# A change to a kernel

A Trainium2 kernel in raw Bass. Each change is traced through the code before it is run; then its result is given, and at the end why.

## The inputs

From the reference program:

~~~python
kernel_name = 'mk_macaron_d1_jaxref_r4_7463c1'
~~~

The reference program's inputs, by name, type and shape:

~~~text
L0_attn_x: float32 [4, 1024, 256]
L0_attn_Wq: float32 [256, 256]
L0_attn_bq: float32 [256]
L0_attn_Wk: float32 [256, 256]
L0_attn_bk: float32 [256]
L0_attn_Wv: float32 [256, 256]
L0_attn_bv: float32 [256]
L0_attn_Wo: float32 [256, 256]
L0_attn_bo: float32 [256]
L0_attn_J_attn: float32 [16, 16, 16]
L0_attn_lambda_attn: float32 []
L0_ffn_Wg: float32 [256, 8]
L0_ffn_W_in: float32 [8, 256, 1024]
L0_ffn_W_out: float32 [8, 512, 256]
~~~

## The kernel

This version passes the check below. Parts that the changes do not touch are left out, as marked.

~~~python
from contextlib import ExitStack
import concourse.bass as bass
from concourse import mybir
F32 = mybir.dt.float32
F32R = mybir.dt.float32r
BF16 = mybir.dt.bfloat16
I32 = mybir.dt.int32
ALU = mybir.AluOpType
ACT = mybir.ActivationFunctionType
AX = mybir.AxisListType
P = 128
BATCH, SEQ, D = 4, 1024, 256
TOK = BATCH * SEQ
NT = TOK // P
KD = D // P
EXP, TOPK, FF = 8, 2, 512
# ... lines 17 to 22 left out
LN_EPS = 1e-5
CHUNKS = [(0, 512), (512, 512), (1024, 256)]
APART = 32
class Kit:
# ... lines 27 to 36 left out
    def sb(self, name, shape, dt=F32, ctx=None):
        return (ctx or self.ctx).enter_context(self.nc.sbuf_tensor(name, shape, dt))
# ... lines 39 to 49 left out
        for sems in [*self.kept.values(), self.passing]:
            for sem in sems:
                eng.sem_clear(sem)
    def sem(self, name):
        return self.ctx.enter_context(self.nc.semaphore(name))
    def sems(self, prefix, names):
        return [self.sem(f"{prefix}_{n}") for n in names.split()]
def chain(kit, eng, sem):
    def link(ins):
        kit.steps[sem] = kit.steps.get(sem, 0) + 1
        ins.then_inc(kit.step_sem(sem), 1)
        eng.wait_ge(kit.step_sem(sem), kit.steps[sem])
# ... lines 62 to 64 left out
    def link(ins):
        link.done += 1
        ins.then_inc(kit.step_sem(sem), 1)
        eng.wait_ge(kit.step_sem(sem), i * steps + (start + link.done))
    link.done = 0
# ... lines 70 to 72 left out
    kit.steps[sem] = kit.steps.get(sem, 0) + trips * steps
def constants(kit):
    nc = kit.nc
    c = {
        "ident": kit.sb("ident", [P, P]),
# ... lines 78 to 82 left out
        "lane": kit.sb("lane", [P, 1]),
# ... lines 84 to 90 stand in the diff
    return c
MASKED = -1e38
HEADS, HD = 16, 16
GH = 4
NG = HEADS // GH
# ... lines 96 to 99 left out
QC = 512
def tile_stats(nc, c, t):
    return nc.vector.bn_stats(c["stats"][:].rearrange("p t s -> p (t s)")[:, bass.ds(t * 6, 6)], c["x"][:, bass.ds(t * D, D)])
# ... lines 103 to 112 left out
def build_constants(kit, c, pool, link):
# ... lines 114 to 117 left out
        link(nc.gpsimd.memset(c[name][:], v))
# ... lines 119 to 126 stand in the diff
                                 fill=MASKED, base=0, pattern=[[-1, P]], channel_multiplier=1))
    link(nc.gpsimd.iota(c["rank_i"][:], pattern=[[-1, EXP]], base=EXP, channel_multiplier=0))
    link(nc.gpsimd.tensor_copy(c["rank"][:], c["rank_i"][:]))
    link(nc.gpsimd.affine_select(out=c["before_tile"][:], in_=c["before_tile"][:], compare_op=ALU.is_ge, fill=0.0,
                                 base=-1, pattern=[[1, NK]], channel_multiplier=-1))
    link(nc.gpsimd.iota(c["spots_i"][:], pattern=[[1, P]], base=0, channel_multiplier=0))
    link(nc.gpsimd.tensor_copy(c["spots"][:], c["spots_i"][:]))
    link(nc.gpsimd.iota(c["lane_i"][:], pattern=[[0, 1]], base=0, channel_multiplier=1))
    link(nc.gpsimd.tensor_copy(c["lane"][:], c["lane_i"][:]))
# ... lines 136 to 159 stand in the diff
    sb = lambda n, dt=F32: kit.sb(f"e{r}_{n}", [P, NIN + NOUT], dt, ctx)
    whole = lambda n: kit.sb(f"e{r}_{n}", [P, SLOTS], I32, ctx)
    held = {"raw": sb("w_raw"), "hi": [sb("w_hi0", F32R)], "lo": [sb("w_lo0", F32R)],
            "token": whole("token"), "sum_row": whole("sum_row"),
            "choice": [kit.sb(f"e{r}_choice{k}", [P, SLOTS], F32, ctx) for k in range(TOPK)]}
# ... lines 165 to 181 left out
def of_heads(o_dram):
    return o_dram.rearrange("g (j r) (a c) -> (g j) r a c", j=GH, a=2)
HEADS_K = P // HD
PER_LANE = HEADS_K * SEQ // P
def sums_of(o_dram, first):
    return of_heads(o_dram)[first:first + HEADS_K, HD, :, :].rearrange("h a (s c) -> h (a s) c", c=PER_LANE)
def inverses_of(inv_dram, first):
    return inv_dram[2 * first:2 * (first + HEADS_K), :].rearrange("r (s c) -> (r s) c", c=PER_LANE)
# ... lines 190 to 193 left out
def load_inverses(eng, inv, inv_dram, i, k, sem):
    b, half = divmod(i, SEQ // QC)
    heads = slice(b * HEADS + k * HEADS_K, b * HEADS + (k + 1) * HEADS_K)
    eng.dma_start(inv[:, k, :], inv_dram.rearrange("(h a) c -> h a c", a=2)[heads, half:half + 1, :]
                  .to_broadcast([HEADS_K, HD, QC])).then_inc(sem, 16)
def project_tile(pe, out, mean, wo, u):
    for k in range(KD):
        last = pe.matmul(out, mean[:, k, u * P:(u + 1) * P], wo[:, k, :], start=(k == 0), stop=(k == KD - 1))
    return last
TAIL = NT - SEQ // P
IN_ATTENTION = TAIL - SEQ // P
def route(kit, c, r, x_dram, wg_dram, w_in_dram, w_out_dram, xn_dram, sum_dram, held, tail=None):
    nc, x, wg = kit.nc, c["x"], c["wg"]
    CH, G = 2, NT // 4
# ... lines 208 to 227 stand in the diff
        earlier = sb("earlier", [NK, NK, EXP], BF16)
        best, rk, slot, keep, column = (sb(n, [P, TOPK, NT]) for n in ("best", "rk", "slot", "keep", "column"))
# ... lines 230 to 233 left out
        tp = [ps(f"tp{u}", [P, KD, 4 * P]) for u in range(2)]
        lgT_ps = ps("lgT", [P, 512])
        lg_ps = [ps(f"lg{i}", [P, 512]) for i in range(CH)]
        rank_ps, list_ps = tp[0][:, 0, :], ps("list", [P, 512])
        tp = [tp[g % 2] for g in range(G)]
        lg = [a[:, 0:U * EXP].rearrange("p (t e) -> p t e", e=EXP) for a in lg_ps]
# ... lines 240 to 277 stand in the diff
                    sp.wait_ge(*normalized(q * 4 + 3))
                    sp.dma_start(xn_dram.rearrange("(t p) d -> p t d", p=P)[:, q * 4:(q + 1) * 4, 0:D],
                                 xn[:, q * 4 * D:(q + 1) * 4 * D].rearrange("p (t d) -> p t d", d=D)).then_inc(rows_out, 16)
# ... lines 281 to 288 left out
            def _(pool):
                link = chain(kit, pool, "pool_step")
# ... lines 291 to 300 stand in the diff
                pool.wait_ge(rows_out, 16 * (NT // 4))
# ... lines 302 to 304 left out
                    gather_slots(nc.gpsimd, held, xn_dram, 0, j)
# ... lines 306 to 361 stand in the diff
                    link(nc.vector.reduce_sum(den[:], prob[:], AX.X))
                    link(nc.vector.reciprocal(den[:], den[:]))
# ... lines 364 to 432 left out
                nc.vector.tensor_tensor(held["lo"][0][:], held["raw"][:], held["hi"][0][:].bitcast(F32),
                                        ALU.subtract).then_inc(w_rest, 1)
            @block.scalar
            def _(act):
# ... lines 437 to 458 stand in the diff
                        act.wait_ge(w_loaded, 32)
                    nc.scalar.copy(held["hi"][0][:, a:b], held["raw"][:, a:b]).then_inc(w_split, 1)
                def normalize(g):
                    for t in range(g * 4, g * 4 + 4):
                        nc.scalar.activation(xn[:, t * D:(t + 1) * D], x[:, t * D:(t + 1) * D], ACT.Identity,
                                             bias=shift[:, t:t + 1], scale=rstd[:, t:t + 1]).then_inc(normed_act, 1)
# ... lines 465 to 501 stand in the diff
# ... lines 502 to 508 left out
            def _(pe):
                pe.wait_ge(c["made"], 1)
                pe.wait_ge(c["wg_in"], 16)
                def transposes(g):
                    others = [z for z in range(g) if tp[z] is tp[g]]
                    if others:
                        pe.wait_ge(xnT_ready, others[-1] + 1)
                    for v in range(4):
                        t = g * 4 + v
                        pe.wait_ge(*normalized(t))
# ... lines 519 to 537 stand in the diff
                    mean_of = tail["mean_third"][v // PER_HALF] if half < 0 else tail["mean"][half]
                    if half >= 0:
                        pe.wait_ge(averaged, half + 1)
                    if v >= NY:
                        pe.wait_ge(y_read, v - NY + 1)
                    for z in range(2):
# ... lines 544 to 581 stand in the diff
# ... lines 582 to 600 left out
        sb = lambda n, s, dt=F32: kit.sb(f"e{r}_{n}", s, dt, ctx)
# ... lines 602 to 612 left out
        tp = ps("tp", [P, KD, 512])
# ... lines 614 to 793 left out
                def transposes(e, u, tile, ci):
                    c0, n = CHUNKS[ci]
                    pe.wait_ge(slots_in[u][ci], (tile + 1) * 16 * (n // P))
                    pe.wait_ge(s_lo_done, e * NC + ci + 1)
                    for j in range(n // P):
                        for k in range(KD):
                            at = (c0 // P + j) * ROW + k * P
                            last = nc.tensor.transpose(tp[:, k, j * P:(j + 1) * P], slots[u][:, at:at + P], c["ident"][:])
                    last.then_inc(s_tposed, 1)
# ... lines 803 to 856 left out
FIRST_LATER = SEQ // QC
ALL_HALVES = BATCH * SEQ // QC
def projections(kit, ctx, w):
    sb = lambda n, s, dt=F32: kit.sb(f"q_{n}", s, dt, ctx)
# ... lines 861 to 864 left out
# ... lines 865 to 871 stand in the diff
    proj["x_in"] = kit.sems("q_x_in", "0 1 2 3")
    return proj
# ... lines 874 to 907 left out
    for t, to, at, n in ((qp, 0, 0, 4 * HD), (qp, 4 * HD, 0, 2 * HD), (kp, 0, 4 * HD, 2 * HD), (kp, 2 * HD, 4 * HD, 4 * HD)):
# ... lines 909 to 915 left out
def project(kit, c, passing, proj, sum_dram, packs, v_dram, group, group_in):
    nc, x = kit.nc, c["x"]
    U = QC // P
# ... lines 919 to 926 stand in the diff
        full = {n: [sb(f"{n}{u}", [P, QC]) for u in range(KD)] for n in ("q", "tq", "t", "k", "tk")}
        tq_hi, tq_lo = ([proj[n], sb(f"{n}1", [P, QC], F32R)] for n in ("tq_hi", "tq_lo"))
        pack = [sb(f"pack{u}", [P, 8, QC], F32R) for u in range(KD)]
        tp = ps("tp", [P, KD, QC])
# ... lines 931 to 940 left out
        HALVES = range(FIRST_LATER)
        with nc.Block() as block:
# ... lines 943 to 977 left out
            def _(dve):
                link = chain(kit, dve, "dve_step")
                tiles_of = lambda b0, b1: slice(b0 * BT, b1 * BT)
                def statistics(b):
                    dve.wait_ge(proj["x_in"][b], 16)
                    for t in range(b * BT, (b + 1) * BT):
                        tile_stats(nc, c, t).then_inc(stats_done, 1)
# ... lines 985 to 1002 stand in the diff
                def splits(i, g):
                    for n, (name, to) in enumerate((("q", pack[g][:, Q_HI, :]), ("tq", tq_hi[g][:]),
# ... lines 1005 to 1053 left out
                nc.vector.tensor_scalar(proj["bias"][:, 2, :], proj["bias"][:, 0, :], 0.25, None, ALU.mult).then_inc(proj["split"], 1)
# ... lines 1055 to 1059 left out
            def _(act):
# ... lines 1061 to 1067 stand in the diff
                def body():
# ... lines 1069 to 1102 left out
                def transposes(i):
                    pe.wait_ge(x_lo_done, i + 1)
                    for u in range(U):
                        pe.wait_ge(normed, i * U + u + 1)
                        for k in range(KD):
                            last = nc.tensor.transpose(tp[:, k, u * P:(u + 1) * P], stage[u][:, k * P:(k + 1) * P], c["ident"][:])
                    last.then_inc(tposed, 1)
# ... lines 1110 to 1150 left out
def attend(kit, c, proj, sum_dram, packs, v_dram, o_dram, inv_dram, wo_dram, bo_dram, group, group_in):
    nc, x = kit.nc, c["x"]
    GROUPS = BATCH * NG
# ... lines 1154 to 1159 left out
    STEPS = [(0, A0), (0, B0), (1, full_pair(0)), (1, full_pair(2)), (1, A1), (1, B1)]
    WIDTH = [1024, 256, 1024, 1024, 1024, 256]
    NS = len(STEPS)
    UNITS = [(0, 0), (3, 0), (1, 0), (4, 0), (2, 0), (5, 0), (4, 1), (6, 0), (5, 1), (7, 0), (6, 1), (7, 1)]
    NU = len(UNITS)
    with ExitStack() as ctx:
        sb = lambda n, s, dt=F32: kit.sb(f"a_{n}", s, dt, ctx)
# ... lines 1167 to 1169 left out
        tail = last_tiles(kit, ctx)
        tiles = [group, second, group_tiles(kit, ctx, 2)]
# ... lines 1172 to 1175 left out
        neg = [c["stats"][:].rearrange("p t s -> p (t s)")[0:KT, 0:P].bitcast(F32R), sb("neg1", [KT, P], F32R)[:]]
        o_sb = [sb(f"o_sb{u}", [P, QC]) for u in range(2)]
        w_hi, w_lo, bias, bv, lam, vals, tq_hi, tq_lo = (proj[n] for n in ("hi", "lo", "bias", "bv", "lam", "vals", "tq_hi", "tq_lo"))
# ... lines 1179 to 1183 left out
        bo, sums, divisors = bv, held_sums[0:EARLY, 0:QC], held_sums[:, QC:QC + PER_LANE]
# ... lines 1185 to 1192 left out
        (made, bo_in, scored, weighed, cleared, mixed, maxed, max_read, topped, turned, negated, o_taken,
         bo_added, sums_in, inverted, inv_out) = kit.sems(
            "a", "made bo_in scored weighed cleared mixed maxed max_read topped turned negated o_taken bo_added sums_in inverted inv_out")
        (normed, tposed, x_hi_done, x_rest, y_done, full_done, xh_in, high, low, t_done, t_full, v_done, v_read, v_out, q_out, k_out, blank) = kit.sems(
# ... lines 1197 to 1203 stand in the diff
        NL = GROUP_LOADS
# ... lines 1205 to 1207 left out
        SHARE = [2] * (NS * GH)
        Q, PER_GROUP, LEAD, LAG = NS * GH, GH * NU, NU, 4
# ... lines 1210 to 1222 left out
        HOSTS = 2 * (len(LATER) - 1)
        INVERT_AT = [10, 12, 14, 16]
        assert len(INVERT_AT) * P == QC
        BO_FROM, BO_TILES = HOSTS + 1, NT // (GROUPS - HOSTS - 2) // 2
# ... lines 1227 to 1256 left out
        def nth(i, g=0):
            return (i - FIRST_LATER) * KD + g
# ... lines 1259 to 1261 left out
        with nc.Block() as block:
            @block.sync
            def _(sp):
# ... lines 1265 to 1305 left out
                for q in range(4):
                    rows = slice(q * TOK // 4, (q + 1) * TOK // 4)
                    sp.dma_start(x[:, q * NT // 4 * D:(q + 1) * NT // 4 * D].rearrange("p (t d) -> p t d", d=D),
                                 sum_dram[rows, :].rearrange("(t p) d -> p t d", p=P)).then_inc(x_back[q], 16)
# ... lines 1310 to 1337 stand in the diff
                for z in range(2):
                    load_attended(sp, tail["mean"][z], o_dram, ALL_HALVES - 2 + z, 0, tail_in[z])
                sp.wait_ge(inverted, len(INVERT_AT) + 1)
# ... lines 1341 to 1347 left out
            def _(pool):
# ... lines 1349 to 1376 left out
                def add_bo(g, n):
                    t0 = ((g - BO_FROM) * 2 + n) * BO_TILES
                    if g == BO_FROM and n == 0:
                        pool.wait_ge(bo_in, 16)
                    pool.wait_ge(x_back[t0 // (NT // 4)], 16)
# ... lines 1382 to 1388 stand in the diff
                    nc.gpsimd.tensor_tensor(tail["mean"][z][:, 0, :], tail["mean"][z][:, 0, :], tail["inv"][z][:, 0, :],
                                            ALU.mult).then_inc(averaged, 1)
# ... lines 1391 to 1396 left out
                def body(g, u):
                    for s in range(NS):
                        for z, (kt, col, q0, w, lead) in enumerate(on_diagonal(s)):
# ... lines 1400 to 1403 left out
                            nc.gpsimd.affine_select(out=block_w, in_=block_w, compare_op=ALU.is_ge, fill=0.0, base=0,
                                                    pattern=[[0, GH], [1, P]], channel_multiplier=-1).then_inc(cleared, 1)
                        if s == 1:
                            if g < HOSTS:
                                rest_of_half(half_in(g), g % 2)
# ... lines 1409 to 1420 stand in the diff
                dve.wait_ge(made, 1)
                dve.sem_inc(turned, 2)
                def norm(i):
                    if nth(i):
                        dve.wait_ge(xh_in, (i - FIRST_LATER) * 16)
# ... lines 1426 to 1433 stand in the diff
# ... lines 1434 to 1608 left out
                        last = nc.tensor.transpose(m_ps[at][:, u * P:(u + 1) * P], xh[:, u * D + k * P:u * D + (k + 1) * P], c["ident"][:])
# ... lines 1610 to 1642 left out
                    nc.tensor.transpose(m_ps[bank((n, h, None))][0:KT, 0:P], tops[h % 2][:], c["ident"][:]).then_inc(turned, 1)
# ... lines 1644 to 1701 left out
        kit = Kit(nc, ctx)
# ... lines 1703 to 1708 left out
        o_dram = scratch("attended", (BATCH * NG, P, SEQ))
        inv_dram = scratch("inverse_sums", (P, QC))
        def mixture(r, out_dram, tail=None):
# ... lines 1712 to 1716 left out
            c["blank"] = kit.sb("blank", [P, ST // 2 * D], F32, first)
# ... lines 1718 to 1728 left out
                    proj["raw"] = kit.sb("q_w_raw", [P, PROJ_W + KD * P], F32, projecting)
# ... lines 1730 to 1758 left out
~~~

## The check

Each version is built for the chip and then run in the instruction-level simulator with its race detector on. The run must end, and the outputs must be finite and agree with the reference within bounds. A version can fail by a data race, a semaphore race, a deadlock, NaN or inf, wrong values, a read of memory that it has not written, or a refusal by the build. The simulator fills memory that was never written with NaN and refuses most reads of bytes that still belong to an earlier tile.

## Change 1, to the kernel above

~~~diff
--- before.py
+++ after.py
@@ -84,7 +84,7 @@
         "aside": kit.sb("aside", [P, SLOTS]),
         "before_tile": kit.sb("before_tile", [NK, NK]),
         "wg": kit.sb("wg", [P, KD, EXP]),
-        "both": kit.sb("both", [APART + EXP, EXP]),
+        "both": kit.sb("both", [3 * APART + EXP, 2 * EXP]),
         "x": kit.sb("x_res", [P, NT * D]),
         "stats": kit.sb("stats", [P, NT, 6]),
     }
@@ -119,8 +119,9 @@
     link(nc.gpsimd.affine_select(out=c["ident"][:], in_=c["ident"][:], compare_op=ALU.not_equal, fill=1.0,
                                  base=0, pattern=[[-1, P]], channel_multiplier=1))
     link(nc.gpsimd.memset(c["both"][:], 0.0))
-    for a in (0, APART):
-        link(nc.gpsimd.tensor_copy(c["both"][a:a + EXP, :], c["ident"][a:a + EXP, a:a + EXP]))
+    for z in range(4):
+        a, to = z * APART, z // KD * EXP
+        link(nc.gpsimd.tensor_copy(c["both"][a:a + EXP, to:to + EXP], c["ident"][a:a + EXP, a:a + EXP]))
     link(nc.gpsimd.affine_select(out=c["before_bf"][:], in_=c["before_bf"][:], compare_op=ALU.is_ge, fill=0.0,
                                  base=-1, pattern=[[1, P]], channel_multiplier=-1))
     link(nc.gpsimd.affine_select(out=c["mask"][:, QC - P:], in_=c["mask"][:, QC - P:], compare_op=ALU.is_ge,
@@ -136,24 +137,22 @@
     link(nc.gpsimd.iota(c["aside_i"][:].rearrange("p (e j) -> p e j", e=EXP), pattern=[[0, EXP], [P, ST]], base=TOK + P, channel_multiplier=1))
     link(nc.gpsimd.tensor_copy(c["aside"][:], c["aside_i"][:]))
     pool.sem_inc(c["made"], 1)
-def variance_of(nc, link, mean, stats, tmp, root_ready):
+def variance_of(nc, link, stats, tmp, root_ready):
     me, qe, mo, qo = stats[:, :, 1], stats[:, :, 2], stats[:, :, 4], stats[:, :, 5]
-    a, b, ve = tmp
-    link(nc.vector.tensor_tensor(mean, me, mo, ALU.add))
-    link(nc.vector.tensor_scalar(mean, mean, 0.5, None, ALU.mult))
+    a, b, ve, _ = tmp
     link(nc.vector.tensor_tensor(a, me, mo, ALU.subtract))
-    link(nc.vector.tensor_tensor(a, a, a, ALU.mult))
     link(nc.vector.tensor_tensor(b, qe, qo, ALU.add))
-    link(nc.vector.tensor_scalar(b, b, 1.0 / D, LN_EPS, ALU.mult, ALU.add))
-    nc.vector.scalar_tensor_tensor(ve, a, 0.25, b, ALU.mult, ALU.add).then_inc(root_ready, 1)
-def rstd_of(nc, link, rstd, tmp, act_ready, done=1):
-    a, b, ve = tmp
+    link(nc.vector.scalar_tensor_tensor(a, a, D / 4, a, ALU.mult, ALU.mult))
+    nc.vector.scalar_tensor_tensor(ve, a, D * LN_EPS, b, ALU.add, ALU.add).then_inc(root_ready, 1)
+def rstd_of(nc, link, stats, rstd, shift, tmp, act_ready, done):
+    a, b, ve, twice = tmp
+    link(nc.vector.tensor_tensor(twice, stats[:, :, 1], stats[:, :, 4], ALU.add))
     nc.vector.wait_ge(act_ready, done)
     link(nc.vector.reciprocal(a, rstd))
-    link(nc.vector.tensor_tensor(b, a, a, ALU.mult))
+    link(nc.vector.scalar_tensor_tensor(b, a, -0.5 / D, a, ALU.mult, ALU.mult))
     link(nc.vector.tensor_tensor(b, b, ve, ALU.mult))
-    link(nc.vector.tensor_scalar(b, b, -0.5, 1.5, ALU.mult, ALU.add))
-    link(nc.vector.tensor_tensor(rstd, a, b, ALU.mult))
+    link(nc.vector.scalar_tensor_tensor(rstd, b, 1.5, a, ALU.add, ALU.mult))
+    return nc.vector.scalar_tensor_tensor(shift, twice, -0.5, rstd, ALU.mult, ALU.mult)
 NIN, NOUT = KD * 2 * FF, KF * D
 W_PARTS = [(z * NIN // 2, (z + 1) * NIN // 2) for z in range(2)] + [(NIN, NIN + NOUT)]
 def expert_weights(kit, ctx, r):
@@ -208,20 +207,20 @@
     U = NT // CH
     PIECES = 4
     N = NK // PIECES
-    HALVES = [slice(0, U), slice(U, NT)]
+    PARTS = [slice(0, U), slice(U, NT)] if r == 0 else [slice(0, U), slice(U, U + U // 2), slice(U + U // 2, NT)]
+    H = G // 2
     with ExitStack() as ctx:
         sb = lambda n, s, dt=F32: kit.sb(f"r{r}_{n}", s, dt, ctx)
         ps = lambda n, s: kit.ps(f"r{r}_{n}", s, ctx)
         is_within = [sb(f"is_within{u}", [P, N, P], BF16) for u in range(2)]
         is_column = [sb(f"is_column{u}", [P, N, SLOTS], BF16) for u in range(2)]
         valued = [sb(f"valued{u}", [P, N, 2 * SLOTS], BF16) for u in range(2)]
-        mean, rstd = sb("mean", [P, NT]), sb("rstd", [P, NT])
-        tmp = [sb(f"tmp{i}", [P, NT]) for i in range(3)]
+        shift, rstd, warm = sb("shift", [P, NT]), sb("rstd", [P, NT]), sb("warm", [P, 1])
+        tmp = [sb(f"tmp{i}", [P, NT]) for i in range(4)]
         xn = sb("xn", [P, NT * D])
         gates = sb("gates", [P, NT, ROW - D])
         xnT = [sb(f"xnT{u}", [P, KD, 4 * P]) for u in range(2)]
-        lgT = [sb(f"lgT{u}", [APART + EXP, 4 * P]) for u in range(2)]
-        shift = sb("shift", [P, U])
+        lgT = [sb(f"lgT{u}", [3 * APART + EXP, 4 * P]) for u in range(2)]
         prob, pick = sb("prob", [P, U, EXP]), sb("pick", [P, U, EXP])
         hot, spot = (sb(n, [P, TOPK, NT, EXP]) for n in ("hot", "spot"))
         hot_bf = sb("hot_bf", [P, TOPK, NT, EXP], BF16)
@@ -240,38 +239,37 @@
         listed_ps, per_tile = list_ps[:, 0:2 * SLOTS], list_ps[0:NK, 2 * SLOTS:2 * SLOTS + EXP]
         stats_done = kit.sem(f"r{r}_stats_done")
         if tail:
-            divisors = sb("divisors", [P, PER_LANE])
+            divisors = sb("divisors", [HEADS_K, KD * QC])
+            spreader = sb("spreader", [HEADS_K, P])
+            spread_ps = tp[0]
             y_at = [list_ps[:], lg_ps[1][:]] + [tp[1][:, k, :] for k in range(KD)]
             NY, PAIRS = len(y_at), SEQ // P // 2
             PER_HALF = PAIRS // 2
             assert NY == PAIRS
-            tp = [tp[0]] * (G // CH) + [tp[1], tp[0]] * (G // CH // 2)
-            sums_in, inverted, inv_out, averaged, y_done, y_read = kit.sems("p", "sums_in inverted inv_out averaged y_done y_read")
+            tp = [tp[0]] * 2 + [tp[0], tp[1]] * (G // 2 - 1)
+            sums_in, spreader_made, spread, averaged, y_done, y_read = kit.sems("p", "sums_in spreader_made spread averaged y_done y_read")
             o_in = kit.sems("p_o_in", "0 1")
         (root_ready, root_done, normed, normed_act, deviated, blank, tposed, xnT_ready, lgT_done, lgT_ready, logits_done, centred, powered, hot_ready, tiles_counted,
          tiles_added, ranked, numbered, is_made, lane_made, within_made, column_made, piece_read, listed, list_ready, rows_out, gates_clear, gates_ready, gates_out, sums_out, w_loaded, w_split, w_rest) = kit.sems_again(
             "route", "root_ready root_done normed normed_act deviated blank tposed xnT_ready lgT_done lgT_ready logits_done centred powered hot_ready tiles_counted "
             "tiles_added ranked numbered is_made lane_made within_made column_made piece_read listed list_ready rows_out gates_clear gates_ready gates_out sums_out w_loaded w_split w_rest")
-        BY_ACT = range(8, U) if r == 0 else range(0, U)
+        BY_ACT = (1, 2, 3) if r == 0 else (0, 1, 2, 3, 4, 5, 7)
+        BY_DVE = [g for g in range(G) if g not in BY_ACT]
         def normalized(t):
-            if t in BY_ACT:
-                return normed_act, t - BY_ACT.start + 1
-            return normed, t + 1 - (len(BY_ACT) if t >= BY_ACT.stop else 0)
+            g, v = divmod(t, 4)
+            if g in BY_ACT:
+                return normed_act, BY_ACT.index(g) * 4 + v + 1
+            return normed, BY_DVE.index(g) * 4 + v + 1
         with nc.Block() as block:
             @block.sync
             def _(sp):
                 if r == 0:
                     load_x(kit, c, nc.sync, x_dram)
                 if tail:
-                    last_heads = BATCH * HEADS - HEADS_K
-                    sp.dma_start(divisors[:], sums_of(tail["o_dram"], last_heads)).then_inc(sums_in, 16)
+                    sp.dma_start(divisors[:], of_heads(tail["o_dram"])[BATCH * HEADS - HEADS_K:BATCH * HEADS, HD, :, :]
+                                 .rearrange("h a c -> h (a c)")).then_inc(sums_in, 16)
                     for z in range(2):
                         load_attended(sp, tail["mean"][z], tail["o_dram"], ALL_HALVES - 2 + z, KD - 1, o_in[z])
-                    sp.wait_ge(inverted, 1)
-                    sp.dma_start(inverses_of(tail["inv_dram"], last_heads), divisors[:]).then_inc(inv_out, 16)
-                    sp.wait_ge(inv_out, 16)
-                    for z in range(2):
-                        load_inverses(sp, tail["inv"][z], tail["inv_dram"], ALL_HALVES - 2 + z, KD - 1, o_in[z])
                     sp.wait_ge(averaged, 2)
                 load_weights(nc.sync, held, w_in_dram, w_out_dram, 0, w_loaded)
                 for q in range(NT // 4):
@@ -291,10 +289,11 @@
                 if r == 0:
                     build_constants(kit, c, pool, link)
                 if tail:
-                    for z in range(2):
-                        pool.wait_ge(o_in[z], 2 * 16)
-                        nc.gpsimd.tensor_tensor(tail["mean"][z][:, KD - 1, :], tail["mean"][z][:, KD - 1, :],
-                                                tail["inv"][z][:, KD - 1, :], ALU.mult).then_inc(averaged, 1)
+                    link(nc.gpsimd.memset(spreader[:], 1.0))
+                    link(nc.gpsimd.affine_select(out=spreader[:], in_=spreader[:], compare_op=ALU.is_ge, fill=0.0,
+                                                 base=0, pattern=[[1, P]], channel_multiplier=-HD))
+                    nc.gpsimd.affine_select(out=spreader[:], in_=spreader[:], compare_op=ALU.is_ge, fill=0.0,
+                                            base=HD - 1, pattern=[[-1, P]], channel_multiplier=HD).then_inc(spreader_made, 1)
                 nc.gpsimd.memset(gates[:], 0.0).then_inc(gates_clear, 1)
                 link(nc.gpsimd.iota(number_i[:], pattern=[[1, NK]], base=1, channel_multiplier=0))
                 nc.gpsimd.tensor_copy(number[:], number_i[:].unsqueeze(2).to_broadcast([P, NK, 2])).then_inc(numbered, 1)
@@ -306,56 +305,81 @@
             @block.vector
             def _(dve):
                 link = chain(kit, dve, "dve_step")
-                nc.vector.memset(lgT_ps[:], 0.0).then_inc(blank, 1)
-                def variances(tiles):
-                    variance_of(nc, link, mean[:, tiles], c["stats"][:, tiles, :], [a[:, tiles] for a in tmp], root_ready)
-                def deviations(tiles, part):
-                    rstd_of(nc, link, rstd[:, tiles], [a[:, tiles] for a in tmp], root_done, part + 1)
-                def normalize(tiles):
-                    for t in tiles:
-                        nc.vector.tensor_scalar(xn[:, t * D:(t + 1) * D], x[:, t * D:(t + 1) * D], mean[:, t:t + 1],
-                                                rstd[:, t:t + 1], ALU.subtract, ALU.mult).then_inc(normed, 1)
-                def shifts():
-                    nc.vector.scalar_tensor_tensor(shift[:], mean[:, HALVES[0]], -1.0, rstd[:, HALVES[0]], ALU.mult, ALU.mult).then_inc(deviated, 1)
-                def add_pairs(first, n):
-                    for v in range(first, first + n):
-                        t = IN_ATTENTION + 2 * v
-                        dve.wait_ge(y_done, v + 1)
-                        xt = x[:, t * D:(t + 2) * D]
-                        nc.vector.tensor_tensor(xt, y_at[v % NY], xt, ALU.add).then_inc(y_read, 1)
-                    for v in range(first, first + n):
-                        dve.wait_ge(y_read, v + 1)
-                        for t in range(IN_ATTENTION + 2 * v, IN_ATTENTION + 2 * v + 2):
-                            tile_stats(nc, c, t).then_inc(stats_done, 1)
+                def variances(part):
+                    tiles = PARTS[part]
+                    variance_of(nc, link, c["stats"][:, tiles, :], [a[:, tiles] for a in tmp], root_ready)
+                def deviations(part):
+                    tiles = PARTS[part]
+                    rstd_of(nc, link, c["stats"][:, tiles, :], rstd[:, tiles], shift[:, tiles], [a[:, tiles] for a in tmp],
+                            root_done, part + 1).then_inc(deviated, 1)
+                def normalize(g):
+                    for t in range(g * 4, g * 4 + 4):
+                        nc.vector.tensor_scalar(xn[:, t * D:(t + 1) * D], x[:, t * D:(t + 1) * D], rstd[:, t:t + 1],
+                                                shift[:, t:t + 1], ALU.mult, ALU.add).then_inc(normed, 1)
+                def add_pair(v):
+                    t = IN_ATTENTION + 2 * v
+                    dve.wait_ge(y_done, v + 1)
+                    xt = x[:, t * D:(t + 2) * D]
+                    nc.vector.tensor_tensor(xt, y_at[v % NY], xt, ALU.add).then_inc(y_read, 1)
+                def pair_stats(v):
+                    dve.wait_ge(y_read, v + 1)
+                    for t in range(IN_ATTENTION + 2 * v, IN_ATTENTION + 2 * v + 2):
+                        tile_stats(nc, c, t).then_inc(stats_done, 1)
+                def average(z):
+                    dve.wait_ge(spread, z + 1)
+                    dve.wait_ge(o_in[z], 16)
+                    of = tail["mean"][z][:, KD - 1, :]
+                    nc.vector.tensor_tensor(of, of, spread_ps[:, z, :], ALU.mult).then_inc(averaged, 1)
                 if tail:
-                    variances(HALVES[0])
-                    dve.wait_ge(sums_in, 16)
-                    nc.vector.reciprocal(divisors[:], divisors[:]).then_inc(inverted, 1)
-                    deviations(HALVES[0], 0)
-                    shifts()
-                    for z in range(2 * PAIRS // PER_HALF):
-                        add_pairs(z * PER_HALF, PER_HALF)
+                    variances(0)
+                    deviations(0)
+                    nc.vector.memset(lgT_ps[:], 0.0).then_inc(blank, 1)
+                    add_pair(0)
+                    add_pair(1)
+                    pair_stats(0)
+                    average(0)
+                    average(1)
+                    pair_stats(1)
+                    add_pair(2)
+                    add_pair(3)
+                    pair_stats(2)
+                    pair_stats(3)
+                    dve.wait_ge(stats_done, 2 * PAIRS)
+                    variances(1)
+                    add_pair(4)
+                    deviations(1)
+                    dve.wait_ge(deviated, 2)
+                    add_pair(5)
+                    pair_stats(4)
+                    pair_stats(5)
+                    add_pair(6)
+                    pair_stats(6)
+                    add_pair(7)
+                    pair_stats(7)
                     dve.wait_ge(stats_done, NT - IN_ATTENTION)
-                    variances(HALVES[1])
-                    deviations(HALVES[1], 1)
-                    normalize(range(U, NT))
+                    variances(2)
+                    deviations(2)
+                    dve.wait_ge(deviated, 3)
+                    normalize(6)
                 else:
-                    for part, tiles in enumerate(HALVES):
+                    nc.vector.memset(lgT_ps[:], 0.0).then_inc(blank, 1)
+                    for part, tiles in enumerate(PARTS):
                         for t in range(NT)[tiles]:
                             if t % (NT // 4) == 0:
                                 dve.wait_ge(c["x_in"][t // (NT // 4)], 16)
                             tile_stats(nc, c, t).then_inc(stats_done, 1)
                         dve.wait_ge(stats_done, tiles.stop)
-                        variances(tiles)
-                        deviations(tiles, part)
-                        if part == 0:
-                            shifts()
-                        normalize([t for t in range(NT)[tiles] if t not in BY_ACT])
+                        variances(part)
+                        deviations(part)
+                        dve.wait_ge(deviated, part + 1)
+                        for g in BY_DVE:
+                            if tiles.start <= g * 4 < tiles.stop:
+                                normalize(g)
                 dve.wait_ge(c["made"], 1)
                 def choose(i):
                     tiles = slice(i * U, (i + 1) * U)
                     wide = lambda a: a.unsqueeze(2).to_broadcast([P, U, EXP])
-                    dve.wait_ge(logits_done, (i + 1) * G // CH)
+                    dve.wait_ge(logits_done, (i + 1) * H // CH)
                     link(nc.vector.reduce_max(den[:], lg[i], AX.X))
                     nc.vector.tensor_tensor(prob[:], lg[i], wide(den[:]), ALU.subtract).then_inc(centred, 1)
                     dve.wait_ge(powered, i + 1)
@@ -437,22 +461,24 @@
                 if r == 0:
                     nc.scalar.dma_start(c["wg"][:], wg_dram.rearrange("(k p) e -> p k e", p=P)).then_inc(c["wg_in"], 16)
                 def roots(part):
-                    tiles = HALVES[part]
+                    tiles = PARTS[part]
                     act.wait_ge(root_ready, part + 1)
-                    nc.scalar.activation(rstd[:, tiles], tmp[2][:, tiles], ACT.Sqrt).then_inc(root_done, 1)
+                    nc.scalar.activation(rstd[:, tiles], tmp[2][:, tiles], ACT.Sqrt, scale=1.0 / D).then_inc(root_done, 1)
                 def turned(g):
                     act.wait_ge(tposed, g + 1)
                     if g >= 2:
-                        act.wait_ge(lgT_done, g - 1)
+                        act.wait_ge(lgT_done, g // 2)
                     nc.scalar.copy(xnT[g % 2][:], tp[g][:]).then_inc(xnT_ready, 1)
-                def taken(g):
-                    act.wait_ge(lgT_done, g + 1)
-                    if g >= 2:
-                        act.wait_ge(logits_done, g - 1)
-                    nc.scalar.copy(lgT[g % 2][:], lgT_ps[0:APART + EXP, :]).then_inc(lgT_ready, 1)
+                def taken(h):
+                    act.wait_ge(lgT_done, h + 1)
+                    if h >= 2:
+                        act.wait_ge(logits_done, h - 1)
+                    nc.scalar.copy(lgT[h % 2][:], lgT_ps[0:3 * APART + EXP, :]).then_inc(lgT_ready, 1)
                 def exponentials(i):
                     act.wait_ge(centred, i + 1)
                     nc.scalar.activation(prob[:], prob[:], ACT.Exp).then_inc(powered, 1)
+                def exp_table():
+                    nc.scalar.activation(warm[:], rstd[:, 0:1], ACT.Exp, scale=0.0)
                 def weights_high(z):
                     a, b = W_PARTS[z]
                     if z == 0:
@@ -465,37 +491,43 @@
                 roots(0)
                 act.wait_ge(deviated, 1)
                 if r == 0:
-                    normalize(2)
-                    turned(0)
-                    normalize(3)
-                    turned(1)
-                    taken(0)
-                    turned(2)
-                    taken(1)
-                    turned(3)
-                    taken(2)
-                    roots(1)
-                else:
-                    normalize(0)
                     normalize(1)
                     turned(0)
                     normalize(2)
-                    taken(0)
                     turned(1)
                     normalize(3)
+                    roots(1)
+                    taken(0)
+                    turned(2)
+                    turned(3)
+                    exp_table()
                     taken(1)
+                    turned(4)
+                    turned(5)
+                else:
+                    for g in range(G // CH):
+                        normalize(g)
+                    roots(1)
+                    turned(0)
+                    act.wait_ge(deviated, 2)
+                    normalize(4)
+                    turned(1)
+                    normalize(5)
+                    roots(2)
+                    taken(0)
                     turned(2)
-                    taken(2)
                     turned(3)
-                    roots(1)
+                    act.wait_ge(deviated, 3)
+                    normalize(7)
+                    taken(1)
+                    exp_table()
+                    turned(4)
+                    turned(5)
+                taken(2)
+                exponentials(0)
+                turned(6)
+                turned(7)
                 taken(3)
-                for g in range(G // CH, G):
-                    turned(g)
-                    if g > G // CH:
-                        taken(g - 1)
-                    if g == G - 2:
-                        exponentials(0)
-                taken(G - 1)
                 exponentials(1)
                 for z in range(len(W_PARTS)):
                     weights_high(z)
@@ -519,19 +551,20 @@
                         for k in range(KD):
                             last = nc.tensor.transpose(tp[g][:, k, v * P:(v + 1) * P], xn[:, t * D + k * P:t * D + (k + 1) * P], c["ident"][:])
                     last.then_inc(tposed, 1)
-                def logits(g):
-                    pe.wait_ge(xnT_ready, g + 1)
-                    if g:
-                        pe.wait_ge(lgT_ready, g)
+                def logits(h):
+                    pe.wait_ge(xnT_ready, 2 * h + 2)
+                    if h:
+                        pe.wait_ge(lgT_ready, h)
                     else:
                         pe.wait_ge(blank, 1)
-                    for k in range(KD):
-                        last = nc.tensor.matmul(lgT_ps[k * APART:k * APART + EXP, :], wg[:, k, :], xnT[g % 2][:, k, :], start=True, stop=True)
+                    for z in range(4):
+                        last = nc.tensor.matmul(lgT_ps[z * APART:z * APART + EXP, :], wg[:, z % KD, :], xnT[z // KD][:, z % KD, :], start=True, stop=True)
                     last.then_inc(lgT_done, 1)
-                def turn_back(g):
-                    pe.wait_ge(lgT_ready, g + 1)
+                def turn_back(h):
+                    pe.wait_ge(lgT_ready, h + 1)
+                    of_pair = lg[h // (H // CH)][:, h % (H // CH) * 8:(h % (H // CH) + 1) * 8, :].rearrange("p (j v) e -> p v j e", j=2)
                     for v in range(4):
-                        last = nc.tensor.matmul(lg[g // (G // CH)][:, (g * 4 + v) % U, :], lgT[g % 2][:, v * P:(v + 1) * P], c["both"][:], start=True, stop=True)
+                        last = nc.tensor.matmul(of_pair[:, v, :, :], lgT[h % 2][:, v * P:(v + 1) * P], c["both"][:], start=True, stop=True)
                     last.then_inc(logits_done, 1)
                 def pair(v):
                     half = v // PER_HALF - PER_HALF
@@ -544,38 +577,45 @@
                         last = project_tile(nc.tensor, y_at[v % NY][:, z * D:(z + 1) * D], mean_of, tail["wo"], 2 * (v % PER_HALF) + z)
                     last.then_inc(y_done, 1)
                 if tail:
-                    for v in range(PAIRS):
+                    pair(0)
+                    pair(1)
+                    pe.wait_ge(spreader_made, 1)
+                    pe.wait_ge(sums_in, 16)
+                    for z in range(2):
+                        nc.tensor.matmul(spread_ps[:, z, :], spreader[:], divisors[:, z * QC:(z + 1) * QC], start=True, stop=True).then_inc(spread, 1)
+                    for v in range(2, PAIRS + 1):
                         pair(v)
                     transposes(0)
-                    for g in range(G // CH):
-                        logits(g)
-                        if g:
-                            turn_back(g - 1)
-                        if g + 1 < G // CH:
-                            transposes(g + 1)
-                        if g == 0:
-                            for v in range(PAIRS, 2 * PAIRS):
-                                pair(v)
-                    turn_back(G // CH - 1)
+                    pair(5)
+                    pair(6)
+                    transposes(1)
+                    pair(7)
+                    logits(0)
                     pe.wait_ge(y_read, 2 * PAIRS)
-                    transposes(G // CH)
-                    transposes(G // CH + 1)
-                    for g in range(G // CH, G):
-                        logits(g)
-                        if g > G // CH:
-                            turn_back(g - 1)
-                        if g + 2 < G:
-                            transposes(g + 2)
+                    transposes(2)
+                    transposes(3)
+                    turn_back(0)
+                    logits(1)
+                    transposes(4)
+                    transposes(5)
+                    turn_back(1)
                 else:
                     transposes(0)
                     transposes(1)
-                    for g in range(G):
-                        logits(g)
-                        if g:
-                            turn_back(g - 1)
-                        if g + 2 < G:
-                            transposes(g + 2)
-                turn_back(G - 1)
+                    logits(0)
+                    transposes(2)
+                    transposes(3)
+                    turn_back(0)
+                    logits(1)
+                    transposes(4)
+                    transposes(5)
+                    turn_back(1)
+                logits(2)
+                transposes(6)
+                transposes(7)
+                turn_back(2)
+                logits(3)
+                turn_back(3)
                 pe.wait_ge(hot_ready, CH)
                 hot_of = hot_bf[:].rearrange("p k t e -> p (k t) e")
                 for e in range(EXP):
@@ -865,7 +905,7 @@
     means = [sb(f"mean_of{i}", [P, KD, QC]) for i in range(4)]
     sb("rest", [P, QC])
     proj = {"w": w, "loads": 3 + 2 * KD + 2 + 1, **weights, "means": means,
-            "bias": sb("bias", [P, 3, KD]), "mean": sb("mean", [P, NT]), "rstd": sb("rstd", [P, NT]),
+            "bias": sb("bias", [P, 3, KD]), "shift": sb("shift", [P, NT]), "rstd": sb("rstd", [P, NT]),
             "vals": sb("vals", [P, NG, U_HALF, GH, HV]),
             "bv": sb("bv", [P, D]), "lam": sb("lam", [P, 1])}
     proj["in"], proj["split"] = kit.sems("q", "w_in w_split")
@@ -919,8 +959,8 @@
     with ExitStack() as ctx:
         sb = lambda n, s, dt=F32: kit.sb(f"q_{n}", s, dt, ctx)
         ps = lambda n, s: kit.ps(f"q_{n}", s, ctx)
-        mean, rstd, vals, raw = proj["mean"], proj["rstd"], proj["vals"], proj["raw"]
-        tmp = [sb(f"tmp{i}", [P, NT]) for i in range(3)]
+        shift, rstd, vals, raw = proj["shift"], proj["rstd"], proj["vals"], proj["raw"]
+        tmp = [sb(f"tmp{i}", [P, NT]) for i in range(4)]
         w_hi, w_lo, bias, bv, lam = (proj[n] for n in ("hi", "lo", "bias", "bv", "lam"))
         stage = [sb(f"stage{u}", [P, D]) for u in range(U)]
         x_hi, x_lo = ([sb(f"{n}{u}", [P, KD, QC], F32R) for u in range(2)] for n in ("x_hi", "x_lo"))
@@ -985,18 +1025,18 @@
                 def variances(b0, b1):
                     ts = tiles_of(b0, b1)
                     dve.wait_ge(stats_done, b1 * BT)
-                    variance_of(nc, link, mean[:, ts], c["stats"][:, ts, :], [a[:, ts] for a in tmp], root_ready)
+                    variance_of(nc, link, c["stats"][:, ts, :], [a[:, ts] for a in tmp], root_ready)
                 def deviations(b0, b1, done):
                     ts = tiles_of(b0, b1)
-                    rstd_of(nc, link, rstd[:, ts], [a[:, ts] for a in tmp], root_done, done)
+                    link(rstd_of(nc, link, c["stats"][:, ts, :], rstd[:, ts], shift[:, ts], [a[:, ts] for a in tmp], root_done, done))
                 dve.sem_inc(tposed, 1)
                 def norm(i):
                     dve.wait_ge(tposed, i + 1)
                     for u in range(U):
                         t = i * U + u
                         nc.vector.tensor_scalar(stage[u][:], x[:, bass.ds(t * D, D)],
-                                                mean[:, bass.ds(t, 1)], rstd[:, bass.ds(t, 1)],
-                                                ALU.subtract, ALU.mult).then_inc(normed, 1)
+                                                rstd[:, bass.ds(t, 1)], shift[:, bass.ds(t, 1)],
+                                                ALU.mult, ALU.add).then_inc(normed, 1)
                 def x_rest(i, half):
                     dve.wait_ge(x_hi_done, i + 1)
                     nc.vector.tensor_tensor(x_lo[half][:], tp[:], x_hi[half][:].bitcast(F32), ALU.subtract).then_inc(x_lo_done, 1)
@@ -1061,7 +1101,7 @@
                 def roots(b0, b1, done):
                     act.wait_ge(root_ready, done)
                     ts = slice(b0 * BT, b1 * BT)
-                    nc.scalar.activation(rstd[:, ts], tmp[2][:, ts], ACT.Sqrt).then_inc(root_done, 1)
+                    nc.scalar.activation(rstd[:, ts], tmp[2][:, ts], ACT.Sqrt, scale=1.0 / D).then_inc(root_done, 1)
                 def x_high(i, half):
                     act.wait_ge(tposed, i + 2)
                     nc.scalar.copy(x_hi[half][:], tp[:]).then_inc(x_hi_done, 1)
@@ -1197,7 +1237,7 @@
             "b", "normed tposed x_hi_done x_rest y_done full_done xh_in high low t_done t_full v_done v_read v_out q_out k_out blank")
         x_back = kit.sems("b_x_back", "0 1 2 3")
         wo_in, averaged, out_done, out_read, stats_done = kit.sems("c", "wo_in averaged out_done out_read stats_done")
-        mean_in, tail_in = kit.sems("c_mean_in", "0 1") * 2 + kit.sems("c_mean_in", "2 3"), kit.sems("c_tail_in", "0 1")
+        mean_in, tail_in = kit.sems("c_mean_in", "0 1 2 3") * 2, kit.sems("c_tail_in", "0 1")
         loaded = [group_in] + kit.sems("a_loaded", "1 2")
         row_in = kit.sems("a_row_in", "0 1 2 3")
         stored = kit.sems("a_stored", "0 1")
@@ -1310,28 +1350,35 @@
                 def all_stored(n):
                     for ch in range(2):
                         sp.wait_ge(stored[ch], OUT0 + n * 16)
-                def load_mean(i):
+                def load_heads(i):
                     for k in range(KD):
                         load_attended(sp, means[i], o_dram, i, k, mean_in[i])
+                def load_divisors(i):
+                    for k in range(KD):
                         load_inverses(sp, invs[i], inv_dram, i, k, mean_in[i])
                 for g in range(HOSTS, GROUPS - NG - 1):
                     next_groups(g, g % NB)
+                for i in range(2):
+                    load_heads(i)
                 all_stored(GROUPS - NG)
                 sp.dma_start(sums, of_heads(o_dram)[0:EARLY // 2, HD, :, :]).then_inc(sums_in, 16)
                 next_groups(GROUPS - NG - 1, (GROUPS - NG - 1) % NB)
+                for i in range(2, 4):
+                    load_heads(i)
                 sp.wait_ge(inverted, len(INVERT_AT))
                 sp.dma_start(inv_dram[0:EARLY, :], sums).then_inc(inv_out, 16)
                 sp.wait_ge(inv_out, 16)
                 for i in range(2):
-                    load_mean(i)
+                    load_divisors(i)
                 next_groups(GROUPS - NG, (GROUPS - NG) % NB)
                 for i in range(2, 4):
                     sp.wait_ge(averaged, i - 1)
-                    load_mean(i)
+                    load_divisors(i)
                 sp.wait_ge(mixed, MIX0 + (GROUPS - 2) * NS)
                 sp.dma_start(tail["wo"][:], wo_dram.rearrange("(k p) d -> p k d", p=P)).then_inc(wo_in, 16)
                 for i in range(4, 6):
-                    load_mean(i)
+                    load_heads(i)
+                    load_divisors(i)
                 all_stored(GROUPS - 2)
                 third = (BATCH - 1) * HEADS
                 sp.dma_start(divisors, sums_of(o_dram, third)).then_inc(sums_in, 16)
@@ -1382,7 +1429,7 @@
                     nc.gpsimd.tensor_tensor(xv[:, t0:t0 + BO_TILES, :], xv[:, t0:t0 + BO_TILES, :],
                                             bo[:].unsqueeze(1).to_broadcast([P, BO_TILES, D]), ALU.add).then_inc(bo_added, 1)
                 def average(i):
-                    pool.wait_ge(mean_in[i], (2 if i in (2, 3) else 1) * 2 * KD * 16)
+                    pool.wait_ge(mean_in[i], (i // 4 + 1) * 2 * KD * 16)
                     nc.gpsimd.tensor_tensor(means[i][:], means[i][:], invs[i][:], ALU.mult).then_inc(averaged, 1)
                 def average_tail(z):
                     pool.wait_ge(tail_in[z], 2 * 16)
@@ -1409,12 +1456,12 @@
                             if g >= GROUPS - 3:
                                 for z in range(2):
                                     average((g - GROUPS + 3) * 2 + z)
-                            if BO_FROM <= g < GROUPS - 1:
-                                for n in range(2):
-                                    add_bo(g, n)
-                    if g == GROUPS - 1:
-                        for z in range(2):
-                            average_tail(z)
+                            if g == GROUPS - 1:
+                                for z in range(2):
+                                    average_tail(z)
+                        if s == (1 if g < GROUPS - 3 else NS - 1) and BO_FROM <= g < GROUPS - 1:
+                            for n in range(2):
+                                add_bo(g, n)
                 groups(body)
             @block.vector
             def _(dve):
@@ -1426,8 +1473,8 @@
                     for u in range(U_HALF):
                         t = i * U_HALF + u
                         here = xh[:, u * D:(u + 1) * D]
-                        nc.vector.tensor_scalar(here, here if nth(i) else x[:, t * D:(t + 1) * D], proj["mean"][:, t:t + 1],
-                                                proj["rstd"][:, t:t + 1], ALU.subtract, ALU.mult).then_inc(normed, 1)
+                        nc.vector.tensor_scalar(here, here if nth(i) else x[:, t * D:(t + 1) * D], proj["rstd"][:, t:t + 1],
+                                                proj["shift"][:, t:t + 1], ALU.mult, ALU.add).then_inc(normed, 1)
                 def rest_of_x(i, k, at):
                     dve.wait_ge(x_hi_done, nth(i, k) + 1)
                     nc.vector.tensor_tensor(x_lo[:, k, :], m_ps[at][:], x_hi[:, k, :].bitcast(F32), ALU.subtract).then_inc(x_rest, 1)
~~~

### Trace

1. Hunks in order.
 - `both` grows to [104, 16], filled by four gpsimd copies.
 - `variance_of`/`rstd_of` are rewritten: a fourth tmp, `shift` instead of `mean`.
 - `route` allocations: `PARTS`, `shift`, `warm`, `lgT` of 104 rows, `divisors` [8, 1024], `spreader` [8, 128], `spread_ps = tp[0]`, a new `tp` list, new semaphores.
 - `normalized` is per group of four tiles. sp drops the inverse round trip. Pool builds `spreader`.
 - The DVE schedule uses `add_pair`, `pair_stats`, `average`.
 - ACT: roots scaled by 1/D, `turned`/`taken` thresholds, `exp_table`.
 - PE: `logits(h)`/`turn_back(h)` over pairs of groups, two spread matmuls.
 - `projections`/`project` use `shift`, with tmp of four.
 - `attend`: `mean_in` is four semaphores used twice, `load_mean` is split, `add_bo` and `average_tail` move, norm uses `shift`.

2. `both`: z=0..3 gives a=0,32,64,96 and to=0,0,8,8. Slices [96:104, 8:16] and `ident[96:104, 96:104]` are in bounds. Each copy is linked, so the Pool cores are ordered by a semaphore.

3. Statistics algebra, with var = (me-mo)²/4 + (qe+qo)/D. Now a = D/4·(me-mo)², and ve = a + D·eps + b = D(var+eps). ACT takes Sqrt with scale 1/D. Then b = -0.5/D·a²·ve and rstd = (b+1.5)·a, the same Newton step. shift = -0.5·(me+mo)·rstd = -mean·rstd, and x·rstd+shift is right. The `ve` write is unlinked, but `wait_ge(act_ready, done)` stands before `a` is rewritten, and `twice` is separate memory. `project` links the returned instruction.

4. Logits. H=4, CH=2. `logits(0)` waits `xnT_ready` 2 and writes rows 0, 32, 64, 96, eight each, in separate quadrants. The memset with `blank` has zeroed rows between; M=8 leaves that data alone. The copy of 104 rows is therefore all written. `turned(2)` and `turned(3)` wait `lgT_done` 1, `turned(6)` waits 3. `taken(2)` waits `logits_done` 1, `taken(3)` waits 2. `choose` waits 2, then 4; four turn-backs supply them.

5. `turn_back(h)`: h=3 uses lg[1], tiles 8..15 of 16. View (j v) with j=2 gives tile 4j+v; the j=1 columns of `both` take rows 64..71 and 96..103, which are group 2h+1. Output [128, 2, 8] holds 16 values, as the moving operand does. Whether the builder compares shapes more strictly is not printed.

6. `normalized`. r=1: BY_DVE=[6], so tile 24 waits `normed` 1; group 7 is BY_ACT index 6, so tile 28 waits 25. ACT order 0..3, 4, 5, 7 matches. r=0: BY_ACT (1,2,3), DVE 0,4,5,6,7 in order. Counts agree.

7. Tail progress. PAIRS=4, PER_HALF=2, NY=4. DVE adds pairs 0 and 1, then `average(0)` waits `spread` 1, which PE gives after pairs 0 and 1. `pair(4)` waits `averaged` 1 and `y_read` 1; `pair(6)` waits `averaged` 2 and `y_read` 3. `variances(1)` needs stats 8, from pairs 0..3. ACT reaches `roots(1)` after groups 0..3, without PE. `pair(7)` needs `y_read` 4. `transposes(2)` follows `y_read` 8; DVE reaches it with `add_pair(7)`. No cycle appears.

8. Is `tp[0]` free when `transposes(0)` writes both its banks? DVE `average(1)` reads `spread_ps[:, 1, :]`. PE before that transpose has waited only for `averaged` 1, in `pair(4)`. `normalized(0..3)` comes from ACT after `deviated` 1, earlier than the averages. No printed wait of PE requires `averaged` 2 until `pair(6)`. So the k=1 bank has an unclosed write-after-read. In time, `pair(4)` has four fp32 matmuls after `averaged` 1, while `average(1)` is a single 512-column DVE operation issued immediately after `average(0)`. An actual overlap is thus unlikely, though a strict happens-before detector would name it.

9. What does `average` compute? Before: `nc.vector.reciprocal(divisors[:], divisors[:]).then_inc(inverted, 1)`, then a store to `inv_dram`, a load to `tail["inv"]`, and a multiply. Now `divisors` loads the same `of_heads(...)[..., HD, :, :]` row, the raw softmax sums. PE waits `sums_in` 16 and takes `divisors` directly.

10. Is the spreader a pure broadcast? Row h keeps columns p with p-16h ≥ 0 and 16h+15-p ≥ 0, so it is ones at head h's 16 lanes. Hence `spread_ps[p, z, c]` is the sum itself, for head p//16. The final line is `nc.vector.tensor_tensor(of, of, spread_ps[:, z, :], ALU.mult)`. No reciprocal remains in any printed line of this path, and `inverted` has left the semaphore list. The last batch's heads 8..15 become attended × sum instead of attended / sum. Causal sums over up to 1024 keys are not 1 in general, so the ratio is sum². This reaches `pair(4)`..`pair(7)`, tiles 24..31, and the residual x. The values stay finite, and the LayerNorm after them shows no division by zero.

11. `attend` loads. Semaphore 0 gets four DMAs of 16 for i=0, so 64, and 128 after i=4; the average wait is (i//4+1)·64. i=4 is issued after `averaged` 2, past the first wait. `load_heads(2)` follows `all_stored(12)`. `load_heads(0)` precedes it and needs groups 0..3; HOSTS=10 is the value that makes the bo tiles total 32, so it comes after `next_groups(10)`. The waits inside `next_groups` and the aliasing of `means` are left out.

12. Space: the tail route gains about 3.8 KiB in `divisors` and 0.5 KiB in `spreader`; the total cannot be formed. `warm` reads the written `rstd`. `average_tail` moves within the last group and keeps its `tail_in` wait.

13. Weighing. The missing reciprocal is wrong on every schedule and nothing in the printed code restores it. The open order on bank 1 of `tp[0]` is the rival and would be reported first by a strict detector; the PE work in between keeps the accesses apart in time. The forecast is finite outputs that differ from the reference, with the data race as second choice.

Verdict before the run: it gives wrong values (chance of passing: 4 in 100).

### Result

The version failed with a data race.

~~~text
PsumBankConflict: PSUM bank conflict (core 0): PE WRITE(r1_tp0_psum) and the earlier DVE READ(r1_tp0_psum) both use PSUM bank 1, partitions 0-31, and nothing orders them: the earlier instruction is DVE instruction #2069 and engine PE is only synchronized with DVE instructions through #2068.
Prior Instruction I-15469 : DVE TensorTensor wait:S[p_o_in_1]>=16 out=[dt.float32@p_mean1_set+512:[[1024, 128], [1, 512]]] in=[dt.float32@p_mean1_set+512:[[1024, 128], [1, 512]], dt.float32@r1_tp0_psum_set+512:[[1024, 128], [1, 512]]] op=AluOpType.mult  update:S[p_averaged]++1
Current Instruction I-15822 :  PE Matmult out=[dt.float32@r1_tp0_psum_set+512:[[1024, 128], [1, 128]]] in=[dt.float32@ident_set:[[128, 128], [1, 128]], dt.float32@r1_xn_set+128:[[8192, 128], [1, 128]]] start_tensor_calc=True stop_tensor_calc=True is_transpose=True tile_size=(128, 128) tile_position=(0, 0) 
~~~

## Trying a fix

Step 8 found it: DVE #2069 is `average(1)` reading bank 1 of `spread_ps`; PE, synchronized through #2068, enters `transposes(0)` without `averaged` 2. That wait must precede the transposes. Steps 9 and 10 found a second fault, the lost reciprocal; a linked one goes into `average`.

~~~diff
--- before.py
+++ after.py
@@ -330,4 +330,5 @@
                     dve.wait_ge(o_in[z], 16)
                     of = tail["mean"][z][:, KD - 1, :]
+                    link(nc.vector.reciprocal(spread_ps[:, z, :], spread_ps[:, z, :]))
                     nc.vector.tensor_tensor(of, of, spread_ps[:, z, :], ALU.mult).then_inc(averaged, 1)
                 if tail:
@@ -586,4 +587,5 @@
                     for v in range(2, PAIRS + 1):
                         pair(v)
+                    pe.wait_ge(averaged, 2)
                     transposes(0)
                     pair(5)
~~~

`averaged` 2 orders both bank reads before the transposes. It needs only `spread` 2, the loads and pairs 0 and 1, all issued earlier by PE, so no cycle forms. The reciprocal runs in place on full fp32 words, each partition holding one head's positive sum, and `link` orders it before the multiply. No memory or semaphore is added. A later race in the tail schedule, hidden until now, is the main risk. Chance of passing: 85 in 100.

The patched version passed the check.

The run confirms that the patch with both hunks passes; it was not run on a chip. It cures the conflict with the exact count. Neither hunk was tested alone, so the reciprocal is not proven by a run. `transposes(0)` can no longer overlap `average(1)`. The forecast's "all issued earlier by PE" does not fit the loads, which `sp` issues; `average(1)` also follows `deviations(0)`, which needs `root_done` from ACT.

## Why change 1 failed

The rule is that accesses of two engines to one bank and the same partitions must be ordered. The Trainium skill's PSUM page asks for the same guard by bank and quadrant. Before the change the averages ran on Pool out of SBUF, with the inverses in `tail["inv"]`, so `tp[0]` held nothing for the DVE to read before `transposes(0)`.

On a chip the order is equally absent. By that page an overlap raises `PSUM_COLLISION` and spoils reads. An overlap is possible, for instance when `average(1)` is held on `o_in[1]`, but `pair(4)` usually leaves time; not run.

The trace in hindsight. Step 8 found the pair, the bank and the missing `averaged` 2, then discounted it as "unlikely" by timing, and step 13 ranked it second. The check includes a race detector, which asks for an ordering and not for distance in time. The trace itself wrote that such a detector would report it first. Step 8 also assumed that `average(1)` runs immediately after `average(0)`, though `dve.wait_ge(o_in[z], 16)` stands between them and I-15469 carries that wait for `p_o_in_1`.

Steps 9 and 10, on the lost reciprocal, fit the printed code. No run shows the wrong values: the first stopped at the conflict, and the patched version already had the reciprocal. Step 10's claim that the values stay finite has some support in the `D * LN_EPS` term of `variance_of`, but no run tests it. Step 11's HOSTS=10 was reasoned backwards, and the total of 32 bo tiles does not single it out: HOSTS=6 and HOSTS=12 give 32 as well. `LATER`, which sets the value, is left out.

To carry over. When a change reuses a PSUM tile of two banks for a result read in two parts, check that the next writer waits, for each bank that it writes, for the last read of that bank. Here `transposes(0)` writes both banks, so the count of the first average is not enough. Where a race detector judges, an absent ordering outranks a later value fault, however much work lies between.
